# A change to a kernel

A Trainium2 kernel in Tile for eight cores. Each change is traced through the code before it is run; then its result is given, and at the end why.

## The inputs

From the reference program:

~~~python
kernel_name = 'mk_adaln_d1_jaxref_r8_3ce4e8'
_drawn_inputs = setup_float32
def setup_float32(seed: int=0):
    np.random.seed(seed)
    _w = jnp.asarray
    def _L0_attn_setup():
        import jax, jax.numpy as jnp
        import numpy as np
        B, S, D = (4, 256, 128)
        H = 16
        HD = D // H
        key = jax.random.key(0)
        ks = jax.random.split(key, 5)
        x = jax.random.normal(ks[0], (B, S, D), dtype=jnp.float32)
        w_qkv = jax.random.normal(ks[1], (3 * D, D), dtype=jnp.float32) * (1.0 / np.sqrt(D))
        b_qkv = jax.random.normal(ks[2], (3 * D,), dtype=jnp.float32) * 0.01
        w_out = jax.random.normal(ks[3], (D, D), dtype=jnp.float32) * (1.0 / np.sqrt(D))
        b_out = jax.random.normal(ks[4], (D,), dtype=jnp.float32) * 0.01
        return {'x': x, 'w_qkv': w_qkv, 'b_qkv': b_qkv, 'w_out': w_out, 'b_out': b_out}
    _L0_attn_in = _L0_attn_setup()
    def _L0_ffn_setup():
        import jax, jax.numpy as jnp
        import numpy as np
        import math
        DMODEL = 128
        DFF = 512
        NUM_EXPERTS = 8
        TOPK = 2
        CAP_FACTOR = 1.25
        EPS = 1.1920929e-07
        def _trunc_normal(key, shape, fan_in, scale=1.0):
            std = scale * (1.0 / fan_in) ** 0.5
            return jax.random.truncated_normal(key, -2.0, 2.0, shape, jnp.float32) * std
        key = jax.random.key(0)
        ks = jax.random.split(key, 5)
        return {'x': jax.random.normal(ks[0], (2, 256, DMODEL), jnp.float32), 'router_weight': _trunc_normal(ks[1], (NUM_EXPERTS, DMODEL), DMODEL), 'ff_pre_act_weight': _trunc_normal(ks[2], (NUM_EXPERTS, DFF, DMODEL), DMODEL), 'gate_weight': _trunc_normal(ks[3], (NUM_EXPERTS, DFF, DMODEL), DMODEL), 'ff_post_act_weight': _trunc_normal(ks[4], (NUM_EXPERTS, DMODEL, DFF), DFF)}
    _L0_ffn_in = _L0_ffn_setup()
    _L0_c = _w((lambda *s: np.random.randn(*s).astype(np.float32) * 0.05)(4, 128))
    _L0_wmod = _w((lambda *s: np.random.randn(*s).astype(np.float32) * 0.05)(128, 6 * 128) * 128 ** (-0.5))
    _d = {'L0_attn_x': _L0_attn_in['x'], 'L0_attn_w_qkv': _L0_attn_in['w_qkv'], 'L0_attn_b_qkv': _L0_attn_in['b_qkv'], 'L0_attn_w_out': _L0_attn_in['w_out'], 'L0_attn_b_out': _L0_attn_in['b_out'], 'L0_ffn_router_weight': _L0_ffn_in['router_weight'], 'L0_ffn_ff_pre_act_weight': _L0_ffn_in['ff_pre_act_weight'], 'L0_ffn_gate_weight': _L0_ffn_in['gate_weight'], 'L0_ffn_ff_post_act_weight': _L0_ffn_in['ff_post_act_weight'], 'L0_c': _L0_c, 'L0_wmod': _L0_wmod}
    _x0 = _d['L0_attn_x']
    _d['L0_attn_x'] = jax.random.normal(jax.random.fold_in(jax.random.key(0), 1), (4, 1024, 128), dtype=_x0.dtype)
    del _x0
    return _d
def setup_float32(seed=0):
    import zlib
    import numpy as np
    out = dict(_drawn_inputs(seed))
    spreads = {}
    factors = {'L0_attn_b_qkv': 8.0, 'L0_attn_b_out': 8.0}
    for name, (base, spread) in spreads.items():
        noise = np.random.default_rng([zlib.crc32(name.encode()), seed]).standard_normal(out[name].shape)
        drawn = base * np.exp(spread * noise) if base else spread * noise
        out[name] = jnp.asarray(drawn.astype(out[name].dtype))
    for name, factor in factors.items():
        out[name] = (out[name] * factor).astype(out[name].dtype)
    return out
def setup_inputs():
    return {k: jnp.asarray(v).astype(jnp.bfloat16) for k, v in setup_float32(0).items()}
~~~

## The kernel

This version passes the check below. Parts that the changes do not touch are left out, as marked.

~~~python
import contextlib
import numpy as np
import ml_dtypes
import concourse.bass as bass
import concourse.tile as tile
from concourse import mybir
from concourse.kernels.custom_comms.mesh import tile_mesh_allgather_device
F32 = mybir.dt.float32
BF = mybir.dt.bfloat16
ALU = mybir.AluOpType
ACTF = mybir.ActivationFunctionType
AX = mybir.AxisListType
GROUPS = [list(range(8))]
ALLC = ("core_a", "core_b", "hbm")
NEG = -1.0e30
CAP = 64
def input_shard_spec():
    return {
        "L0_attn_x": (("core_a", "core_b"), None, None),
        "L0_c": (("core_a", "core_b"), None),
        "L0_ffn_ff_pre_act_weight": (ALLC, None, None),
        "L0_ffn_gate_weight": (ALLC, None, None),
        "L0_ffn_ff_post_act_weight": (ALLC, None, None),
    }
def _consts():
    ident = np.eye(128, dtype=np.float32)
    tri = np.triu(np.ones((128, 128), np.float32), 1)
    iota = np.tile(np.arange(1, CAP + 1, dtype=np.float32)[None, :], (128, 1))
# ... lines 29 to 46 left out
def _slow_consts():
# ... lines 48 to 53 left out
    lower = np.tile(np.tril(np.ones((8, 8), np.float32), -1).reshape(1, 64), (128, 1))
# ... lines 55 to 67 left out
def kernel(tc, ins, outs):
# ... lines 69 to 88 left out
    wd_d = nc.dram_tensor("wscratch", [128, 8, 32], F32)
    with (
        contextlib.ExitStack() as stack,
        tc.tile_pool(name="const", bufs=1) as cp,
        tc.tile_pool(name="work", bufs=2) as wp,
        tc.tile_pool(name="small", bufs=3) as sp,
        tc.tile_pool(name="pp", bufs=4) as ppool,
        tc.tile_pool(name="psS", bufs=2, space=bass.MemoryType.PSUM) as psS,
        tc.tile_pool(name="psG", bufs=1, space=bass.MemoryType.PSUM) as psG,
        tc.tile_pool(name="psY", bufs=1, space=bass.MemoryType.PSUM) as psY,
        tc.tile_pool(name="psM", bufs=1, space=bass.MemoryType.PSUM) as psM,
    ):
        dum = cp.tile([128, 1], F32, name="dum")
        half = cp.tile([128, 1], F32, name="half")
        xt = cp.tile([128, 8, 128], BF, name="xt")
        xn = x_d[0].rearrange("(j t) d -> t j d", t=128)
        cc_ = cp.tile([128, 1], BF, name="ccol")
        wmod = cp.tile([128, 768], BF, name="wmod")
        cs0 = cp.tile([128, 144], BF, name="cs0")
        cs1 = cp.tile([128, 320], BF, name="cs1")
        ident, hm16 = cs0[:, 0:128], cs0[:, 128:144]
        tri, iota1, ones = cs1[:, 0:128], cs1[:, 128:192], cs1[:, 192:320]
        wq_n = cp.tile([128, 3, 128], BF, name="wq_n")
        bq = cp.tile([128, 4], BF, name="bq")
        cper = cp.tile([128, 256], BF, name="cper")
        perm, mk128 = cper[:, 0:128], cper[:, 128:256]
        we_n = cp.tile([128, 3, 512], BF, name="we_n")
        xv2 = x_d[0].rearrange("(m q t) d -> t q m d", t=2, q=128)
        xo = cp.tile([128, 4, 128], BF, name="xo")
        wo_n = cp.tile([128, 128], BF, name="wo_n")
        rw_n = cp.tile([8, 128], BF, name="rw_n")
        V = cp.tile([128, 8, 16, 9], BF, name="V")
        mine = [cp.tile([128, 128], BF, name=f"mine{i}") for i in range(4)]
        every = [cp.tile([128, 8, 128], BF, name=f"every{i}") for i in range(4)]
        wmine = cp.tile([128, 1536], BF, name="wmine")
        wall = cp.tile([128, 8, 1536], BF, name="wall")
        mhalf = half[:]
        ok = cp.tile([128, 4, 40], BF, name="ok")
        stat = cp.tile([128, 16], BF, name="stat")
        statall = cp.tile([128, 8, 16], BF, name="statall")
        flag = cp.tile([128, 1], mybir.dt.int32, name="flag")
        cc = stack.enter_context(tc.collective(replica_groups=GROUPS, shared_outs=[wall[:], statall[:]] + [t[:] for t in every], sems=6))
        wsem, gsem, *osem = cc.sems
        ET = mybir.EngineType
# ... lines 133 to 138 left out
        wz = cp.tile([128, 512], BF, name="wz")
        nc.vector.memset(wz[:], 0.0)
        def warm(k, n=512):
            wt = psS.tile([128, 2, 512], F32, name="warm", tag="S")
            for _ in range(k):
                nc.tensor.matmul(wt[:, 0, 0:n], lhsT=wz[:, 0:128], rhs=wz[:, 0:n], start=True, stop=True, skip_group_check=True)
# ... lines 145 to 169 left out
        st = cp.tile([128, 8, 6], F32, name="st1")
        mv = cp.tile([128, 8, 2], F32, name="mv1")
        rstd = cp.tile([128, 8], F32, name="rstd1")
        ve = cp.tile([128, 8], F32, name="ve1")
        xh = cp.tile([128, 8, 128], BF, name="xh")
        hT = cp.tile([128, 8, 128], BF, name="hT")
        QT = cp.tile([128, 512], BF, name="QT")
        KT = cp.tile([128, 1024], BF, name="KT")
        Qb = cp.tile([128, 4, 16, 128], BF, name="Qb")
        wT = cp.tile([128, 3, 128], BF, name="wT")
        mod = cp.tile([128, 8], F32, name="mod")
        oc = cp.tile([128, 2], F32, name="oc")
        qb = cp.tile([128, 2], F32, name="qb")
        gg = cp.tile([128, 2], F32, name="gg")
        hm = cp.tile([128, 16, 128], BF, name="hm_x")
        def gg_chain():
            sgn = sp.tile([128, 2], F32, name="sgn")
            gv = mod[:, 2:6:3]
            nc.vector.tensor_scalar(sgn[:], gv, 0.0, 2.0, ALU.is_ge, ALU.mult)
            nc.vector.tensor_scalar(sgn[:], sgn[:], -1.0, None, ALU.add)
            nc.vector.tensor_tensor(gg[:], gv, sgn[:], ALU.mult)
            nc.vector.scalar_tensor_tensor(gg[:], gg[:], 0.25, sgn[:], ALU.max, ALU.mult)
        def ln_stats(a, b):
            for j in range(a, b):
                nc.vector.bn_stats(st[:, j], xt[:, j])
            for j in range(a, b):
                nc.vector.bn_aggr(mv[:, j], st[:, j])
            nc.vector.tensor_scalar(ve[:, a:b], mv[:, a:b, 1], 1e-5, None, ALU.add)
            nc.gpsimd.tensor_tensor(rstd[:, a:b], ve[:, a:b], mhalf.to_broadcast([128, b - a]), ALU.pow)
        def ln_xh(a, b):
            for j in range(a, b):
                nc.vector.tensor_scalar(xh[:, j], xt[:, j], mv[:, j, 0:1], rstd[:, j : j + 1], ALU.subtract, ALU.mult)
        def perm_mm(tp, a, b):
            for j in range(a, b):
                nc.tensor.matmul(tp[:, (j - a) * 128 : (j - a + 1) * 128], lhsT=xh[:, j], rhs=perm, start=True, stop=True, skip_group_check=True)
        def q_mm(ps, i):
            nc.tensor.matmul(ps[:, 0:128], lhsT=wT[:, 0], rhs=hT[:, 2 * i : 2 * i + 2, 0:64], start=True, stop=True, skip_group_check=True)
        def qb_mul(eng, i, a, b):
            eng.tensor_tensor(Qb[:, i, a:b], QT[:, i * 128 : (i + 1) * 128].unsqueeze(1).to_broadcast([128, b - a, 128]), hm[:, a:b], ALU.mult)
        def v_evac(eng, ps, a, b):
            o, n = V[:, a:b, :, 0:8], ps.rearrange("p (j h e) -> p j h e", j=b - a, h=16)
            if eng is nc.scalar:
                eng.activation(o, n, ACTF.Copy)
            else:
                eng.tensor_copy(o, n)
        th = sp.tile([128, 1], F32, name="cth")
        nc.scalar.activation(th[:], cc_[:], ACTF.Tanh, scale=0.5)
        ln_stats(0, 2)
        th2 = sp.tile([128, 1], F32, name="cth2")
        nc.vector.tensor_scalar(th2[:], th[:], 0.5, 0.5, ALU.mult, ALU.add)
        sc = sp.tile([128, 1], BF, name="csil")
        nc.vector.tensor_tensor(sc[:], th2[:], cc_[:], ALU.mult)
        modp = psM.tile([128, 512], F32, name="m", tag="m")
        tpw = psG.tile([128, 1024], BF, name="tpw", tag="g")
# ... lines 224 to 237 left out
        Pd = [cp.tile([128, 2, 512], BF, name=f"Pd{n}") for n in range(4)]
        P0 = [cp.tile([128, 2, 512], BF, name=f"P0{n}") for n in range(3)]
        for t in P0:
            nc.gpsimd.memset(t[:, :, 0:64], 0.0)
            nc.gpsimd.memset(t[:, :, 256:320], 0.0)
        nc.gpsimd.memset(V[:, :, :, 8:9], 1.0)
        warm(1, 128)
        ps0 = psS.tile([128, 1024], F32, name="ps0", tag="S")
        ps1 = psS.tile([128, 1024], F32, name="ps1", tag="S")
        perm_mm(ps0, 0, 2)
        nc.scalar.activation(hT[:, 0:2].rearrange("p a b -> p (a b)"), ps0[:, 0:256], ACTF.Identity, bias=mod[:, 0:1], scale=oc[:, 0:1])
        nc.scalar.activation(hm[:, 8:12], hm16[:, 8:12].unsqueeze(2).to_broadcast([128, 4, 128]), ACTF.Copy)
        nc.tensor.matmul(ps1[:, 0:512], lhsT=wz[:, 0:128], rhs=wz[:], start=True, stop=True, skip_group_check=True)
        q_mm(ps1[:, 0:128], 0)
        nc.tensor.matmul(ps1[:, 512:768], lhsT=wT[:, 1], rhs=hT[:, 0:2].rearrange("p a b -> p (a b)"), start=True, stop=True, skip_group_check=True)
        for j in range(2):
            nc.tensor.matmul(ps0[:, 512 + j * 128 : 640 + j * 128], lhsT=hT[:, j], rhs=wT[:, 2], start=True, stop=True, skip_group_check=True)
        nc.scalar.activation(QT[:, 0:128], ps1[:, 0:128], ACTF.Identity, bias=qb[:, 0:1], scale=8.0 ** -0.5)
        nc.vector.tensor_scalar(KT[:, 0:256], ps1[:, 512:768], qb[:, 1:2], None, ALU.add)
        qb_mul(nc.vector, 0, 0, 4)
        nc.scalar.activation(hm[:, 12:16], hm16[:, 12:16].unsqueeze(2).to_broadcast([128, 4, 128]), ACTF.Copy)
        v_evac(nc.scalar, ps0[:, 512:768], 0, 2)
        for z in range(1, 4):
            qb_mul(nc.vector, 0, 4 * z, 4 * z + 4)
        ln_xh(2, 4)
        for t in Pd:
            nc.gpsimd.memset(t[:, :, 0:64], 0.0)
        woT = cp.tile([128, 136], BF, name="woT")
        rwT = woT[:, 128:136]
        dgs = cp.tile([128, 128], BF, name="dgs")
        gbb = cp.tile([128, 128], F32, name="gbb")
        rwo = cp.tile([128, 16], BF, name="rwo")
        cst = cp.tile([128, 8], F32, name="cst")
        def prep(a, b, tiles, late):
            n = b - a
            if late:
                ln_stats(a, b)
                yield 1, False, False
                ln_xh(a, b)
            ps = psG.tile([128, 512], F32, name="psx", tag="g")
            perm_mm(ps, a, b)
            o = hT[:, a:b].rearrange("p a b -> p (a b)")
            if late:
                yield 1, False, False
            nc.scalar.activation(o, ps[:, 0 : n * 128], ACTF.Identity, bias=mod[:, 0:1], scale=oc[:, 0:1])
            yield 1, False, False
            nt = len(tiles) * 128
            psv = psG.tile([128, 512], F32, name="psv", tag="p")
            psq = psv[:, 256:512]
            for t, i in enumerate(tiles):
                q_mm(psq[:, t * 128 : t * 128 + 128], i)
            nc.tensor.matmul(ps[:, 0 : n * 128], lhsT=wT[:, 1], rhs=o, start=True, stop=True, skip_group_check=True)
            for j in range(a, b):
                nc.tensor.matmul(psv[:, (j - a) * 128 : 128 + (j - a) * 128], lhsT=hT[:, j], rhs=wT[:, 2], start=True, stop=True, skip_group_check=True)
            yield 1, False, False
            q0 = tiles[0] * 128
            nc.scalar.activation(QT[:, q0 : q0 + nt], psq[:, 0:nt], ACTF.Identity, bias=qb[:, 0:1], scale=8.0 ** -0.5)
            nc.vector.tensor_scalar(KT[:, a * 128 : b * 128], ps[:, 0 : n * 128], qb[:, 1:2], None, ALU.add)
            v_evac(nc.scalar, psv[:, 0 : n * 128], a, b)
            if tiles[0] == 3:
                add(qb3(), 1)
            elif late:
                qb_mul(nc.vector, 2, 0, 4)
                qb_mul(nc.gpsimd, 2, 8, 12)
                yield 1, False, False
                qb_mul(nc.vector, 2, 4, 8)
                qb_mul(nc.gpsimd, 2, 12, 16)
                add(preps[3])
            else:
                for z in range(4):
                    qb_mul(nc.vector, tiles[0], 4 * z, 4 * z + 4)
                add(preps[2])
        def qb3():
            qb_mul(nc.gpsimd, 3, 0, 4)
            qb_mul(nc.vector, 3, 8, 12)
            yield 1, False, False
            qb_mul(nc.gpsimd, 3, 4, 8)
            yield 1, False, False
            qb_mul(nc.vector, 3, 12, 16)
            yield 1, False, False
        def misc_setup():
            wo_s = cp.tile([128, 128], BF, name="wo_s")
            nc.vector.tensor_scalar(wo_s[:], wo_n[:], gg[:, 0:1], None, ALU.mult)
            dg = cp.tile([128, 128], BF, name="dg")
            nc.vector.tensor_scalar(dg[:], ident, gg[:, 1:2], None, ALU.mult)
            bog = sp.tile([128, 2], F32, name="bog")
            nc.vector.tensor_tensor(bog[:, 0:1], bq[:, 3:4], gg[:, 0:1], ALU.mult)
            yield 1, True, False
            tp = psM.tile([128, 1024], BF, name="m", tag="m")
# ... lines 327 to 332 left out
            bcp = psM.tile([128, 512], F32, name="m", tag="m")
# ... lines 334 to 342 left out
        def weights():
            for m in range(3):
                yield 0, True, False
                tp = psM.tile([128, 1024], BF, name="m", tag="m")
                for c in range(4):
                    nc.tensor.transpose(tp[:, c * 128 : (c + 1) * 128], we_n[:, m, c * 128 : (c + 1) * 128], ident)
                yield 1, False, True
                nc.scalar.activation(wmine[:, m * 512 : (m + 1) * 512], tp[:, 0:512], ACTF.Copy)
            yield 1, False, False
            cc.remote_dma_broadcast_einops(wall[:], wmine[:], remote_sem=wsem, repeat="R p f -> S p R f")
            cc.wait_inc(wsem, 16, acquire=[wall[:]], expected_ns=9000)
            yield 1, False, False
# ... lines 355 to 403 left out
        def ydum(k):
            nc.tensor.matmul(ybank[:, 144 : 144 + k], lhsT=wz[:, 0:128], rhs=wz[:, 0:k], start=False, stop=True, skip_group_check=True)
        def emit_qk(u):
            i, pieces = u[0], u[1]
            S = psS.tile([128, 2, 512], F32, name="Sc", tag="S")
# ... lines 409 to 421 left out
        def emit_exp(u, S):
            pt = u[2]
            if pt is None:
                pt = ppool.tile([128, 2, 512], BF, name="Pf")
            nc.scalar.activation(u[3](pt), u[3](S), ACTF.Exp)
            return pt
        def emit_mask(u, pt):
            for (eng, sl, m_) in u[4]:
                eng.tensor_tensor(sl(pt), sl(pt), m_, ALU.mult)
        def emit_pv(u, pt, y, first):
            for (bk, col, h, j, qo, w) in u[1]:
                nc.tensor.matmul(
                    y[:, h, :], lhsT=pt[:, bk, col + w - 128 : col + w], rhs=V[:, j, h, :],
                    start=first, stop=True, skip_group_check=True,
                )
                first = False
        def post(i, y):
            def mt(dt=F32):
                if i == 3:
                    z = psS.tile([128, 1024 if dt == F32 else 2048], dt, name="mS", tag="S")
                    return z
                return psM.tile([128, 512 if dt == F32 else 1024], dt, name="m", tag="m")
            hold = i < 3
            wm = warm
            def ok_d():
                nc.gpsimd.tensor_scalar(ok[:, i, 0:16], rD[:], 1e-30, None, ALU.is_ge)
                nc.gpsimd.tensor_scalar(ok[:, i, 16:32], rD[:], 1e25, None, ALU.is_le)
            def ok_m():
                nc.gpsimd.tensor_scalar(ok[:, i, 32:40], pm[:], float(CAP), None, ALU.is_le)
                nc.gpsimd.tensor_tensor(stat[:, 0:8], stat[:, 0:8], M[:], ALU.add)
            if i == 3:
                rD = sp.tile([128, 16], F32, name="rD")
                nc.vector.reciprocal(rD[:], y[:, :, 8])
                yn = wp.tile([128, 16, 8], BF, name="yn")
# ... lines 456 to 462 left out
                yT = wp.tile([128, 128], BF, name="yT")
# ... lines 464 to 469 left out
                x1 = wp.tile([128, 128], F32, name="x1")
                nc.vector.tensor_tensor(x1[:], xo[:, i], po[:, 0:128], ALU.add)
                st2 = sp.tile([128, 6], F32, name="st2")
                nc.vector.bn_stats(st2[:], x1[:])
                mv2 = sp.tile([128, 2], F32, name="mv2")
                nc.vector.bn_aggr(mv2[:], st2[:])
                xc = wp.tile([128, 128], BF, name="xc")
                nc.vector.tensor_scalar(xc[:], x1[:], mv2[:, 0:1], None, ALU.subtract)
                ve2 = sp.tile([128, 1], F32, name="ve2")
                nc.vector.tensor_scalar(ve2[:], mv2[:, 1:2], 1e-5, None, ALU.add)
                rs = sp.tile([128, 1], F32, name="rs2")
# ... lines 481 to 485 left out
                xcT = wp.tile([128, 128], BF, name="xcT")
# ... lines 487 to 490 left out
                xh2 = wp.tile([128, 128], BF, name="xh2")
                lg = sp.tile([128, 8], F32, name="lg3")
                nc.vector.scalar_tensor_tensor(lg[:], pl[:, 0:8], rs[:], cst[:], ALU.mult, ALU.add)
                pl = lg
                m8 = sp.tile([128, 8], F32, name="m8")
                nc.vector.max(m8[:], pl[:, 0:8])
                M = sp.tile([128, 8], BF, name="M")
                nc.vector.tensor_scalar(M[:], pl[:, 0:8], m8[:, 1:2], None, ALU.is_ge)
                nh = sp.tile([128, 1], F32, name="nh")
                nc.vector.tensor_scalar(nh[:], m8[:, 1:2], -0.5, None, ALU.mult)
                E1 = sp.tile([128, 8], F32, name="E1")
# ... lines 502 to 508 left out
                T = sp.tile([128, 1], F32, name="T")
                nc.scalar.activation(T[:], m8[:, 0:1], ACTF.Tanh, bias=nh[:], scale=0.5)
                pm = sp.tile([128, 8], BF, name="pm")
                nc.vector.scalar_tensor_tensor(pm[:], pp[:, 0:8], 1.0, M[:], ALU.add, ALU.mult)
                ok_m()
                P = wp.tile([128, 8, CAP], BF, name="P")
# ... lines 515 to 518 left out
                w2 = sp.tile([128, 1], F32, name="w2")
                nc.vector.tensor_scalar(w2[:], T[:], -0.5, 0.5, ALU.mult, ALU.add)
                A = sp.tile([128, 8], F32, name="A")
                nc.vector.tensor_scalar(A[:], E1[:], T[:], w2[:], ALU.mult, ALU.add)
                W = sp.tile([128, 8], BF, name="W")
                nc.vector.tensor_tensor(W[:], A[:], M[:], ALU.mult)
                Pw = wp.tile([128, 8, CAP], BF, name="Pw")
                nc.gpsimd.tensor_tensor(Pw[:], P[:], W[:].unsqueeze(2).to_broadcast([128, 8, CAP]), ALU.mult)
                hG = wp.tile([128, 8, CAP], BF, name="hG")
# ... lines 528 to 532 left out
                PT = wp.tile([128, 4, 128], BF, name="PT")
                def pw_t():
                    tp = psY.tile([128, 1024], BF, name="y")
                    for kk in range(4):
                        nc.tensor.transpose(tp[:, kk * 128 : (kk + 1) * 128], Pw[:, 2 * kk : 2 * kk + 2].rearrange("p a b -> p (a b)"), ident)
                    return tp
                yield 1, False, False
            else:
                rD = sp.tile([128, 16], F32, name="rD")
                nc.vector.reciprocal(rD[:], y[:, :, 8])
                yn = wp.tile([128, 16, 8], BF, name="yn")
# ... lines 544 to 550 left out
                yT = wp.tile([128, 128], BF, name="yT")
# ... lines 552 to 556 left out
                x1 = wp.tile([128, 128], F32, name="x1")
                nc.vector.tensor_tensor(x1[:], xo[:, i], po[:, 0:128], ALU.add)
                st2 = sp.tile([128, 6], F32, name="st2")
                nc.vector.bn_stats(st2[:], x1[:])
                mv2 = sp.tile([128, 2], F32, name="mv2")
                nc.vector.bn_aggr(mv2[:], st2[:])
                ve2 = sp.tile([128, 1], F32, name="ve2")
                nc.vector.tensor_scalar(ve2[:], mv2[:, 1:2], 1e-5, None, ALU.add)
                rs = sp.tile([128, 1], F32, name="rs2")
                nc.gpsimd.tensor_tensor(rs[:], ve2[:], mhalf, ALU.pow)
                yield 1, hold, False
                xh2 = wp.tile([128, 128], BF, name="xh2")
# ... lines 569 to 572 left out
                h2T = wp.tile([128, 128], BF, name="h2T")
                nc.vector.tensor_scalar(h2T[:], tp[:, 0:128], oc[:, 1:2], mod[:, 3:4], ALU.mult, ALU.add)
                pl = mt()
                nc.tensor.matmul(pl[:, 0:8], lhsT=h2T[:], rhs=rwT, start=True, stop=True)
                yield 1, False, hold
                m8 = sp.tile([128, 8], F32, name="m8")
                nc.vector.max(m8[:], pl[:, 0:8])
                M = sp.tile([128, 8], BF, name="M")
                nc.vector.tensor_scalar(M[:], pl[:, 0:8], m8[:, 1:2], None, ALU.is_ge)
                nh = sp.tile([128, 1], F32, name="nh")
                nc.vector.tensor_scalar(nh[:], m8[:, 1:2], -0.5, None, ALU.mult)
                E1 = sp.tile([128, 8], F32, name="E1")
                nc.vector.tensor_scalar(E1[:], pl[:, 0:8], m8[:, 0:1], None, ALU.is_equal)
                pp = mt()
                nc.tensor.matmul(pp[:, 0:8], lhsT=tri, rhs=M[:], start=True, stop=True)
                yield 1, False, hold
                T = sp.tile([128, 1], F32, name="T")
                nc.scalar.activation(T[:], m8[:, 0:1], ACTF.Tanh, bias=nh[:], scale=0.5)
                pm = sp.tile([128, 8], BF, name="pm")
                nc.vector.scalar_tensor_tensor(pm[:], pp[:, 0:8], 1.0, M[:], ALU.add, ALU.mult)
                P = wp.tile([128, 8, CAP], BF, name="P")
                nc.vector.tensor_tensor(P[:], pm[:].unsqueeze(2).to_broadcast([128, 8, CAP]), iota1.unsqueeze(1).to_broadcast([128, 8, CAP]), ALU.is_equal)
                pg = mt()
                nc.tensor.matmul(pg[:, 0:512], lhsT=xh2[:], rhs=P[:].rearrange("p a b -> p (a b)"), start=True, stop=True)
                w2 = sp.tile([128, 1], F32, name="w2")
                nc.vector.tensor_scalar(w2[:], T[:], -0.5, 0.5, ALU.mult, ALU.add)
                A = sp.tile([128, 8], F32, name="A")
                nc.vector.tensor_scalar(A[:], E1[:], T[:], w2[:], ALU.mult, ALU.add)
                W = sp.tile([128, 8], BF, name="W")
                nc.vector.tensor_tensor(W[:], A[:], M[:], ALU.mult)
                Pw = wp.tile([128, 8, CAP], BF, name="Pw")
                nc.gpsimd.tensor_tensor(Pw[:], P[:], W[:].unsqueeze(2).to_broadcast([128, 8, CAP]), ALU.mult)
                yield 1, False, hold
                hG = wp.tile([128, 8, CAP], BF, name="hG")
                nc.scalar.activation(hG[:].rearrange("p a b -> p (a b)"), pg[:, 0:512], ACTF.Identity, bias=mod[:, 3:4], scale=oc[:, 1:2])
                tp = mt(BF)
                for kk in range(4):
                    nc.tensor.transpose(tp[:, kk * 128 : (kk + 1) * 128], Pw[:, 2 * kk : 2 * kk + 2].rearrange("p a b -> p (a b)"), ident)
                yield 1, False, hold
                PT = wp.tile([128, 4, 128], BF, name="PT")
                nc.vector.tensor_copy(PT[:].rearrange("p a b -> p (a b)"), tp[:, 0:512])
# ... lines 614 to 619 left out
            def gp_mm(k):
                if i == 3 and k == 2:
                    g_ = psG.tile([128, 512], F32, name="gg_", tag="g")
                    p_ = psG.tile([128, 512], F32, name="gp_", tag="p")
                    gps[k] = (g_[:], p_[:])
                elif i == 3:
                    gt = psS.tile([128, 2, 512], F32, name="gt", tag="S")
                    gps[k] = (gt[:, 0], gt[:, 1])
                else:
                    g_ = psM.tile([128, 512], F32, name="m", tag="m") if k % 2 else psG.tile([128, 512], F32, name="gg_", tag="g")
                    p_ = psG.tile([128, 512], F32, name="gp_", tag="p")
                    gps[k] = (g_[:], p_[:])
                for m in (0, 1):
                    for e in range(2):
                        for c in range(4):
                            o = (c * 2 + e) * CAP
                            nc.tensor.matmul(
                                gps[k][m][:, o : o + CAP],
                                lhsT=wall[:, 2 * k + e, m * 512 + c * 128 : m * 512 + (c + 1) * 128],
                                rhs=hG[:, 2 * k + e], start=True, stop=True, skip_group_check=True,
                            )
            def silu(k):
                t = wp.tile([128, 512], BF, name="tanh")
                a = wp.tile([128, 4, 2, CAP], BF, name=f"a{k}")
                acts.append(a)
                if tail[0]:
                    if i == 2:
                        v = wp.tile([128, 512], BF, name="v")
                        nc.scalar.activation(v[:], gps[k][1], ACTF.Copy)
                        nc.scalar.activation(t[:], gps[k][0], ACTF.Silu)
                        ts[k] = (t, v, None)
                        return
                    nc.scalar.activation(t[:], gps[k][0], ACTF.Silu)
                    nc.vector.tensor_tensor(a[:].rearrange("p a b c -> p (a b c)"), gps[k][1], t[:], ALU.mult)
                    return
                v = wp.tile([128, 512], BF, name="v")
                nc.vector.tensor_scalar(v[:], gps[k][1], 0.5, None, ALU.mult)
                nc.scalar.activation(t[:], gps[k][0], ACTF.Tanh, scale=0.5)
                ts[k] = (t, v)
            def glu(k):
                if k not in ts:
                    return
                t, v = ts[k][:2]
                if len(ts[k]) == 3:
                    nc.vector.tensor_tensor(acts[k][:].rearrange("p a b c -> p (a b c)"), v[:], t[:], ALU.mult)
                    return
                u = wp.tile([128, 512], BF, name="u")
                nc.vector.scalar_tensor_tensor(u[:], t[:], 1.0, gps[k][0], ALU.add, ALU.mult)
                eng = nc.vector if k == 3 else nc.gpsimd
                eng.tensor_tensor(acts[k][:].rearrange("p a b c -> p (a b c)"), v[:], u[:], ALU.mult)
            def pe_mm(k):
                for e in range(2):
                    for c in range(4):
                        nc.tensor.matmul(
                            pe[64 * e : 64 * e + 64, k], lhsT=acts[k][:, c, e],
                            rhs=wall[:, 2 * k + e, 1024 + c * 128 : 1024 + (c + 1) * 128],
                            start=(k == (2 if i == 3 and k >= 2 else 0) and c == 0), stop=(c == 3), skip_group_check=True,
                        )
            gp_mm(0)
            if i == 3:
                gp_mm(1)
                eo = wp.tile([128, 4, 128], BF, name="eo")
                def fin(k, pb):
                    nc.vector.tensor_tensor(eo[:, k : k + 2], pb, gbb[:].unsqueeze(1).to_broadcast([128, 2, 128]), ALU.mult)
                def fin_mm(k):
                    for kk in (k, k + 1):
                        nc.tensor.matmul(pf[:, 0:128], lhsT=PT[:, kk], rhs=eo[:, kk], start=(kk == 0), stop=(kk == 3))
                v4 = lambda t: t.rearrange("p (a b) -> p a b", a=4)
                silu(0)
# ... lines 689 to 693 left out
                pe_t = psM.tile([128, 512], F32, name="m", tag="m")
# ... lines 695 to 697 left out
                silu(3)
                nc.vector.tensor_copy(PT[:].rearrange("p a b -> p (a b)"), pwt[:, 0:512])
                yield 1, False, False
                pf = psY.tile([128, 512], F32, name="y")[:]
                pe_2 = psS.tile([128, 2, 512], F32, name="pe2", tag="S")
# ... lines 703 to 708 left out
                fin_mm(2)
                nc.vector.tensor_tensor(mine[i][:], pf[:, 0:128], x1[:], ALU.add)
            else:
                ffn[0] += 1
                yield 1, False, hold
                for k in range(4):
                    if tail[0] and k:
                        silu(k)
                        yield 1, False, hold
                        glu(k - 1)
                        if k < 3:
                            gp_mm(k + 1)
                            silu(k + 1)
                        yield 1, False, hold
                        if k == 1:
                            glu(1)
                            yield 1, False, hold
                            gp_mm(3)
                            glu(2)
                            silu(3)
                            yield 1, False, hold
                        elif k == 2:
                            glu(2)
                            yield 1, False, hold
                        break
                    if k:
                        glu(k - 1)
                    silu(k)
                    if k < 3:
                        gp_mm(k + 1)
                    yield 1, False, hold
                pe_t = psG.tile([128, 512], F32, name="pe", tag="p")
                pe = pe_t[:].rearrange("p (a b) -> p a b", a=4)
# ... lines 742 to 748 left out
            if i < 3:
                if not tail[0]:
                    yield 1, False, False
                eo = wp.tile([128, 4, 128], BF, name="eo")
                nc.scalar.activation(eo[:], pe, ACTF.Copy)
                yield 1, False, False
                if tail[0]:
                    pf = psY.tile([128, 512], F32, name="y")[:]
                else:
                    pf = psG.tile([128, 512], F32, name="pf", tag="g")[:]
                for k in range(4):
                    nc.tensor.matmul(pf[:, 0:128], lhsT=PT[:, k], rhs=eo[:, k], start=(k == 0), stop=(k == 3))
                fg = wp.tile([128, 128], F32, name="fg")
                if tail[0]:
                    pfs = wp.tile([128, 128], F32, name="pfs")
                    nc.scalar.activation(pfs[:], pf[:, 0:128], ACTF.Copy)
                    yield 1, False, False
                    nc.gpsimd.tensor_tensor(fg[:], pfs[:], gbb[:], ALU.mult)
                    nc.gpsimd.tensor_tensor(mine[i][:], x1[:], fg[:], ALU.add)
                else:
                    yield 1, False, False
                    nc.vector.tensor_tensor(fg[:], pf[:, 0:128], gbb[:], ALU.mult)
                    nc.vector.tensor_tensor(mine[i][:], x1[:], fg[:], ALU.add)
                    yield 1, False, False
            cc.remote_dma_broadcast_einops(every[i][:], mine[i][:], remote_sem=osem[i], repeat="R p f -> S p R f")
            cc.wait_inc(osem[i], 16, acquire=[every[i][:]], expected_ns=3000)
            nc.sync.dma_start(out=ov[i], in_=every[i][:].rearrange("p (b h) d -> p b (h d)", h=2))
            yield 1, False, False
        lanes = []
        tail = [False]
        clock = [0]
        mlock = [None]
        def run_lanes(final=False):
            for ln in list(lanes):
                while ln in lanes and (final or ln["t"] <= clock[0]):
                    if ln["m"] and mlock[0] not in (None, ln["g"]):
                        break
                    try:
                        gap, need, hold_m = next(ln["g"])
                        if hold_m:
                            mlock[0] = ln["g"]
                        elif mlock[0] is ln["g"]:
                            mlock[0] = None
                        ln["t"], ln["m"] = clock[0] + gap, need
                    except StopIteration:
                        lanes.remove(ln)
                        if mlock[0] is ln["g"]:
                            mlock[0] = None
        def add(g, delay=0, first=False):
            lanes.insert(0 if first else len(lanes), {"g": g, "t": clock[0] + delay, "m": False})
        def drain(g):
            while any(ln["g"] is g for ln in lanes):
                run_lanes()
                clock[0] += 1
        preps = {1: prep(2, 4, [1], False), 2: prep(4, 6, [2], True), 3: prep(6, 8, [3], True)}
        add(preps[1])
        add(weights())
# ... lines 806 to 808 left out
        N = len(units)
        S = emit_qk(units[0])
        y = None
        pts = {}
        def pv(n):
            nonlocal y, ybank
            i = units[n][0]
            first = n == 0 or units[n - 1][0] != i
            if first:
                ybank = psY.tile([128, 512], F32, name="y")
                y = ybank[:, 0:144].rearrange("p (a b) -> p a b", b=9)
            emit_pv(units[n], pts.pop(n), y, first)
            if n + 1 == N or units[n + 1][0] != i:
                add(post(i, y), delay=i // 3, first=i == 2)
        for n, u in enumerate(units):
# ... lines 824 to 838 left out
            S = Sn
# ... lines 840 to 844 left out
        gt = psS.tile([128, 2, 512], F32, name="gsum", tag="S")
        nc.tensor.matmul(gt[:, 0, 0:128], lhsT=ones, rhs=statall[:].rearrange("p a b -> p (a b)"), start=True, stop=True)
        tot = sp.tile([128, 16], F32, name="tot")
        nc.vector.reduce_sum(tot[:], gt[:, 0, 0:128].rearrange("p (r s) -> p s r", s=16), axis=AX.X)
        tok = sp.tile([128, 12], F32, name="tok")
# ... lines 850 to 858 left out
        def slow():
            with tc.tile_pool(name="slow", bufs=1) as lp, tc.tile_pool(name="slow2", bufs=1) as l2:
                pid2 = nc.sync.partition_id()
                smask = lp.tile([128, 4, 1024], BF, name="smask")
                nc.sync.dma_start(out=smask[:].rearrange("p a b -> p (a b)"), in_=smask_d[bass.ds(pid2 % 2, 1)].squeeze(0))
                myidx = lp.tile([128, 4], F32, name="myidx")
                nc.sync.dma_start(out=myidx[:], in_=idx_d[bass.ds(pid2, 1)].squeeze(0))
                lower = lp.tile([128, 64], F32, name="lower")
                nc.sync.dma_start(out=lower[:], in_=lower_d[:, :])
                order = lp.tile([128, 4096], F32, name="order")
                nc.sync.dma_start(out=order[:], in_=order_d[0:1, :].to_broadcast([128, 4096]))
                yall = lp.tile([128, 64, 9], F32, name="yall")
                x1s = lp.tile([128, 4, 128], F32, name="x1s")
                h2s = lp.tile([128, 4, 128], BF, name="h2s")
                wts = lp.tile([128, 4, 8], F32, name="wts")
                wrk = lp.tile([128, 8, 4], F32, name="wrk")
                Qf = Qb[:].rearrange("p i h q -> p (i h) q")
                with tc.For_i(0, 64, 1) as n:
                    qn = l2.tile([128, 128], BF, name="qn")
                    nc.vector.tensor_copy(qn[:].unsqueeze(1), Qf[:, bass.ds(n, 1), :])
                    vn = l2.tile([128, 8, 9], BF, name="vn")
                    nc.vector.tensor_copy(vn[:].unsqueeze(2), V[:, :, bass.ds(n % 16, 1), :])
                    S = psS.tile([128, 2, 512], F32, name="Sl", tag="S")
                    for j in range(8):
                        nc.tensor.matmul(S[:, j // 4, (j % 4) * 128 : (j % 4 + 1) * 128], lhsT=qn[:], rhs=KT[:, j * 128 : (j + 1) * 128], start=True, stop=True, skip_group_check=True)
                    Sm = l2.tile([128, 1024], F32, name="Sm", tag="b4")
                    nc.vector.tensor_tensor(Sm[:].unsqueeze(1), S[:].rearrange("p a b -> p (a b)").unsqueeze(1), smask[:, bass.ds(n // 16, 1), :], ALU.add)
                    mx = l2.tile([128, 1], F32, name="mx")
                    nc.vector.reduce_max(mx[:], Sm[:], axis=AX.X)
                    nc.vector.tensor_scalar(Sm[:], Sm[:], mx[:], None, ALU.subtract)
                    Pb = l2.tile([128, 1024], BF, name="Pb", tag="b2")
                    nc.scalar.activation(Pb[:], Sm[:], ACTF.Exp)
                    tp = psG.tile([128, 1024], BF, name="tpl", tag="g")
                    for j in range(8):
                        nc.tensor.transpose(tp[:, j * 128 : (j + 1) * 128], Pb[:, j * 128 : (j + 1) * 128], ident)
                    Pt = l2.tile([128, 1024], BF, name="Pt")
                    nc.vector.tensor_copy(Pt[:], tp[:])
                    yp = psM.tile([128, 512], F32, name="m", tag="m")
# ... lines 897 to 899 left out
                with tc.For_i(0, 4, 1) as i:
                    yi = l2.tile([128, 16, 9], F32, name="yi")
                    nc.vector.tensor_copy(yi[:].unsqueeze(1), yall[:].rearrange("p (i h) e -> p i h e", i=4)[:, bass.ds(i, 1)])
                    rD = l2.tile([128, 16], F32, name="rDl")
                    nc.vector.reciprocal(rD[:], yi[:, :, 8])
                    yn = l2.tile([128, 16, 8], BF, name="ynl")
                    nc.vector.tensor_tensor(yn[:], yi[:, :, 0:8], rD[:].unsqueeze(2).to_broadcast([128, 16, 8]), ALU.mult)
                    tp = psG.tile([128, 1024], BF, name="tpl", tag="g")
                    nc.tensor.transpose(tp[:, 0:128], yn[:].rearrange("p a b -> p (a b)"), ident)
                    yT = l2.tile([128, 128], BF, name="yTl")
                    nc.vector.tensor_copy(yT[:], tp[:, 0:128])
                    po = psM.tile([128, 512], F32, name="m", tag="m")
                    nc.tensor.matmul(po[:, 0:128], lhsT=ones, rhs=dgs[:], start=True, stop=False)
                    nc.tensor.matmul(po[:, 0:128], lhsT=yT[:], rhs=woT[:, 0:128], start=False, stop=True)
                    xi = l2.tile([128, 128], F32, name="xi")
                    nc.vector.tensor_tensor(xi[:].unsqueeze(1), xo[:, bass.ds(i, 1), :], po[:, 0:128].unsqueeze(1), ALU.add)
                    nc.vector.tensor_copy(x1s[:, bass.ds(i, 1), :], xi[:].unsqueeze(1))
                    st2 = l2.tile([128, 6], F32, name="st2l")
                    nc.vector.bn_stats(st2[:], xi[:])
                    mv2 = l2.tile([128, 2], F32, name="mv2l")
                    nc.vector.bn_aggr(mv2[:], st2[:])
                    ve2 = l2.tile([128, 1], F32, name="ve2l")
                    nc.vector.tensor_scalar(ve2[:], mv2[:, 1:2], 1e-5, None, ALU.add)
                    rs = l2.tile([128, 1], F32, name="rs2l")
                    nc.gpsimd.tensor_tensor(rs[:], ve2[:], mhalf, ALU.pow)
                    xh2 = l2.tile([128, 128], BF, name="xh2l")
                    nc.vector.tensor_scalar(xh2[:], xi[:], mv2[:, 0:1], rs[:], ALU.subtract, ALU.mult)
                    tp2 = psG.tile([128, 1024], BF, name="tpl", tag="g")
                    nc.tensor.transpose(tp2[:, 0:128], xh2[:], ident)
                    hi = l2.tile([128, 128], BF, name="hi")
                    nc.vector.tensor_scalar(hi[:], tp2[:, 0:128], oc[:, 1:2], mod[:, 3:4], ALU.mult, ALU.add)
                    nc.vector.tensor_copy(h2s[:, bass.ds(i, 1), :], hi[:].unsqueeze(1))
                    pl = psM.tile([128, 512], F32, name="m", tag="m")
                    nc.tensor.matmul(pl[:, 0:8], lhsT=hi[:], rhs=rwT, start=True, stop=True)
                    lg = l2.tile([128, 8], F32, name="lg")
                    nc.vector.tensor_copy(lg[:], pl[:, 0:8])
                    G = l2.tile([128, 8, 8], F32, name="Gt")
                    Q = l2.tile([128, 8, 8], F32, name="Qt")
# ... lines 938 to 943 left out
                    sel = l2.tile([128, 8], F32, name="sel")
                    nc.vector.reduce_sum(sel[:], G[:], axis=AX.X)
                    nc.vector.tensor_scalar(sel[:], sel[:], 2.0, None, ALU.is_lt)
                    mx = l2.tile([128, 1], F32, name="mxr")
                    nc.vector.reduce_max(mx[:], lg[:], axis=AX.X)
                    nc.vector.tensor_scalar(lg[:], lg[:], mx[:], None, ALU.subtract)
                    ex = l2.tile([128, 8], F32, name="exl")
                    nc.scalar.activation(ex[:], lg[:], ACTF.Exp)
                    nc.vector.tensor_tensor(ex[:], ex[:], sel[:], ALU.mult)
                    sm = l2.tile([128, 1], F32, name="smr")
# ... lines 954 to 959 left out
                wev = lp.tile([128, 8, 32], F32, name="wev")
                tile_mesh_allgather_device(tc, wev[:], wrk[:].rearrange("p a b -> p (a b)"), "R p f -> S p R f", replica_groups=GROUPS)
                wv = lp.tile([128, 8, 8, 4], F32, name="wv")
                nc.vector.tensor_copy(wv[:], wev[:].rearrange("p r (e i) -> p e r i", e=8))
                nc.sync.dma_start(out=wd_d[:, :, :], in_=wv[:].rearrange("p e r i -> p e (r i)"))
                kwT = lp.tile([128, 8, 4], F32, name="kwT")
                with tc.For_i(0, 8, 1) as e:
                    wb = lp.tile([128, 128, 32], F32, name="wb")
                    nc.sync.dma_start(out=wb[:].unsqueeze(2), in_=wd_d[:, bass.ds(e, 1), :].unsqueeze(0).to_broadcast([128, 128, 1, 32]))
                    wbf = wb[:].rearrange("p a b -> p (a b)")
                    wc = l2.tile([128, 4], F32, name="wc")
                    nc.vector.tensor_copy(wc[:].unsqueeze(1), wrk[:, bass.ds(e, 1), :])
                    rk = l2.tile([128, 4], F32, name="rk")
                    for i in range(4):
                        gb_ = lp.tile([128, 4096], BF, name="cgb", tag="big")
# ... lines 975 to 979 left out
                kw = lp.tile([128, 4, 8], F32, name="kw")
                nc.vector.tensor_tensor(kw[:], kwT[:].rearrange("p e i -> p i e"), wts[:], ALU.mult)
                ks = lp.tile([128, 4], F32, name="ks")
# ... lines 983 to 986 left out
                acc = lp.tile([128, 4, 128], F32, name="accl")
                nc.vector.memset(acc[:], 0.0)
                with tc.For_i(0, 32, 1) as n:
                    i_, e_ = bass.ds(n // 8, 1), bass.ds(n % 8, 1)
                    wn = l2.tile([128, 2048], BF, name="wn", tag="b4")
                    nc.vector.tensor_copy(wn[:, 0:1536].unsqueeze(1), wall[:, e_, :])
                    hn = l2.tile([128, 128], BF, name="hn")
                    nc.vector.tensor_copy(hn[:].unsqueeze(1), h2s[:, i_, :])
                    kn = l2.tile([128, 1], F32, name="kn")
                    nc.vector.tensor_copy(kn[:].unsqueeze(1), kw[:].rearrange("p i e -> p (i e)")[:, bass.ds(n, 1)].unsqueeze(2))
                    g_ = psG.tile([128, 512], F32, name="gg_", tag="g")
                    p_ = psG.tile([128, 512], F32, name="gp_", tag="p")
# ... lines 999 to 1001 left out
                    t = l2.tile([128, 512], F32, name="tl", tag="b2")
# ... lines 1003 to 1005 left out
                    a = l2.tile([128, 512], BF, name="al")
                    nc.vector.tensor_tensor(a[:], t[:], p_[:], ALU.mult)
                    po = psM.tile([128, 512], F32, name="m", tag="m")
# ... lines 1009 to 1012 left out
                mine_s = lp.tile([128, 4, 128], BF, name="mine_s")
                nc.vector.tensor_tensor(mine_s[:], acc[:], x1s[:], ALU.add)
                es = lp.tile([128, 4096], BF, name="cgb", tag="big")[:].rearrange("p (r f) -> p r f", r=8)
# ... lines 1016 to 1023 left out
~~~

## The check

Each version is built for the chip and then run in the instruction-level simulator with its race detector on. The run must end, and the outputs must be finite and agree with the reference within bounds. A version can fail by a data race, a semaphore race, a deadlock, NaN or inf, wrong values, a read of memory that it has not written, or a refusal by the build. The simulator fills memory that was never written with NaN and refuses most reads of bytes that still belong to an earlier tile. Tile gives a tile its slot at its first write; tiles of one tag take their slots in the order in which the code first writes them, while other ready work may be reordered; a deadlock over slots is found when the kernel is built. The race detector takes semaphore waits and drains, with what follows from them, as order. Queue order serves between TensorE's matmuls and transposes, except in the row-tile case below; on another engine it does not order a compute instruction's write after an earlier compute instruction's read, whatever the distance. It also counts as data races, when nothing orders them, two engines on one PSUM bank and 32-partition quadrant, reads included; two matmuls from different row tiles of one tiling mode into one bank and quadrant; and two Pool instructions in which different Q7 cores both read or both write the same 16 partitions, the cores being counted from each operand's start partition. A wait on an engine's compute instruction covers its earlier compute instructions. Most reads of SBUF or PSUM bytes last written under another tensor's name are refused, padding included.

## Change 1, to the kernel above

~~~diff
--- before.py
+++ after.py
@@ -271,9 +271,13 @@
         def prep(a, b, tiles, late):
             n = b - a
             if late:
-                ln_stats(a, b)
-                yield 1, False, False
-                ln_xh(a, b)
+                if a == 4:
+                    ln_stats(4, 8)
+                    yield 1, False, False
+                    ln_xh(a, b)
+                else:
+                    ln_xh(a, b)
+                    yield 1, False, False
             ps = psG.tile([128, 512], F32, name="psx", tag="g")
             perm_mm(ps, a, b)
             o = hT[:, a:b].rearrange("p a b -> p (a b)")
@@ -605,12 +609,8 @@
                 yield 1, False, hold
                 hG = wp.tile([128, 8, CAP], BF, name="hG")
                 nc.scalar.activation(hG[:].rearrange("p a b -> p (a b)"), pg[:, 0:512], ACTF.Identity, bias=mod[:, 3:4], scale=oc[:, 1:2])
-                tp = mt(BF)
-                for kk in range(4):
-                    nc.tensor.transpose(tp[:, kk * 128 : (kk + 1) * 128], Pw[:, 2 * kk : 2 * kk + 2].rearrange("p a b -> p (a b)"), ident)
                 yield 1, False, hold
                 PT = wp.tile([128, 4, 128], BF, name="PT")
-                nc.vector.tensor_copy(PT[:].rearrange("p a b -> p (a b)"), tp[:, 0:512])
             if i < 3:
                 ok_d()
                 ok_m()
@@ -675,6 +675,8 @@
                             rhs=wall[:, 2 * k + e, 1024 + c * 128 : 1024 + (c + 1) * 128],
                             start=(k == (2 if i == 3 and k >= 2 else 0) and c == 0), stop=(c == 3), skip_group_check=True,
                         )
+            while any(ln["g"] in preps.values() for ln in lanes):
+                yield 1, False, hold
             gp_mm(0)
             if i == 3:
                 gp_mm(1)
@@ -710,7 +712,11 @@
                 nc.vector.tensor_tensor(mine[i][:], pf[:, 0:128], x1[:], ALU.add)
             else:
                 ffn[0] += 1
+                tp = mt(BF)
+                for kk in range(4):
+                    nc.tensor.transpose(tp[:, kk * 128 : (kk + 1) * 128], Pw[:, 2 * kk : 2 * kk + 2].rearrange("p a b -> p (a b)"), ident)
                 yield 1, False, hold
+                nc.vector.tensor_copy(PT[:].rearrange("p a b -> p (a b)"), tp[:, 0:512])
                 for k in range(4):
                     if tail[0] and k:
                         silu(k)
@@ -759,17 +765,15 @@
                 for k in range(4):
                     nc.tensor.matmul(pf[:, 0:128], lhsT=PT[:, k], rhs=eo[:, k], start=(k == 0), stop=(k == 3))
                 fg = wp.tile([128, 128], F32, name="fg")
+                pfs = wp.tile([128, 128], F32, name="pfs")
                 if tail[0]:
-                    pfs = wp.tile([128, 128], F32, name="pfs")
                     nc.scalar.activation(pfs[:], pf[:, 0:128], ACTF.Copy)
                     yield 1, False, False
-                    nc.gpsimd.tensor_tensor(fg[:], pfs[:], gbb[:], ALU.mult)
-                    nc.gpsimd.tensor_tensor(mine[i][:], x1[:], fg[:], ALU.add)
                 else:
                     yield 1, False, False
-                    nc.vector.tensor_tensor(fg[:], pf[:, 0:128], gbb[:], ALU.mult)
-                    nc.vector.tensor_tensor(mine[i][:], x1[:], fg[:], ALU.add)
-                    yield 1, False, False
+                    nc.scalar.activation(pfs[:], pf[:, 0:128], ACTF.Copy)
+                nc.gpsimd.tensor_tensor(fg[:], pfs[:], gbb[:], ALU.mult)
+                nc.gpsimd.tensor_tensor(mine[i][:], x1[:], fg[:], ALU.add)
             cc.remote_dma_broadcast_einops(every[i][:], mine[i][:], remote_sem=osem[i], repeat="R p f -> S p R f")
             cc.wait_inc(osem[i], 16, acquire=[every[i][:]], expected_ns=3000)
             nc.sync.dma_start(out=ov[i], in_=every[i][:].rearrange("p (b h) d -> p b (h d)", h=2))
~~~

### Trace

1. Hunks, in order.
 - Hunk 1, `prep`: for `a == 4` the statistics call becomes `ln_stats(4, 8)`. For `a == 6` it disappears, and `ln_xh` comes before the yield. Touches `st`, `mv`, `ve`, `rstd`, `xh`.
 - Hunk 2, `post` for i < 3: the four `Pw` transposes and the `PT` copy are removed. The `PT` tile() call and both yields stay. Touches psM tag "m".
 - Hunk 3: a `while` loop before `gp_mm(0)` yields as long as a prep generator is in `lanes`. Touches psG tags "g" and "p" only through order.
 - Hunk 4: the transposes come back after `gp_mm(0)` and `ffn[0] += 1`. The `PT` copy comes after the yield.
 - Hunk 5: off the tail, `pf` is now evacuated by ScalarE into `pfs`, and GpSimd does both final operations. The last yield of that branch is gone.

2. Does prep 3 read statistics that nobody wrote? `preps[2]` is `prep(4, 6, [2], True)`, so it runs `ln_stats(4, 8)`: `bn_stats` and `bn_aggr` for j = 4, 5, 6, 7, then `ve[:, 4:8]`, then `rstd[:, 4:8]` with `mhalf.to_broadcast([128, 4])`. Output and both inputs of the power are [128, 4] in SBUF, legal on GpSimd. `preps[3]` is `prep(6, 8, [3], True)` and reads `mv[:, 6:8]` and `rstd[:, 6:8]`. It enters the lanes only at `add(preps[3])`, at the end of prep 2, so in program order the writes precede the reads. Tile makes the GpSimd-to-VectorE wait from those accesses. `xt[:, 6:8]` is now read earlier; its load is in omitted lines, and Tile orders a read after a load that was issued before it. prep 2 starts only once prep 1 ends, well after the setup code that already reads `xt[:, 0:4]`. Only an unseen late load of the rest could disturb this, and no printed line suggests one.

3. Are prep 3's yields kept? Before: stats, yield, `ln_xh` and `perm_mm`, yield, activation. After: `ln_xh`, yield, `perm_mm`, yield, activation. The count is the same, and psG "g" is still first written after the first yield.

4. Can the new `while` spin for ever? It tests `ln["g"] in preps.values()`; generators compare by identity. Each yield is `1, False, hold`. In `run_lanes` the lane's `t` becomes clock + 1, so in an ordinary pass it leaves after one trip and other lanes run. For i < 3 the yield keeps `mlock`. All prep yields are `1, False, False`, so `ln["m"]` is False for them and the line `if ln["m"] and mlock[0] not in (None, ln["g"])` never stops a prep. Thus every prep ends in a bounded number of clocks.

5. What about `run_lanes(final=True)`, where `final or ...` makes one lane run without leaving? A spinning post ahead of a live prep would then never return at build time. Prep 1 has four yields from clock 0, prep 2 has five or six, prep 3 four, so all are gone by about clock 16. Tile 3's units need K blocks 6 and 7 and Q tile 3, which prep 3 emits, so prep 3 must be finished before the units end or the passing code would read unwritten `KT`. The final drain therefore finds no prep. Is there a gap between preps in which the test is falsely empty? prep 1 calls `add(preps[2])` before it stops, and prep 2 likewise adds prep 3, so the chain stays visible.

6. Does holding `mlock` longer starve a lane whose output post 0 needs? `weights()` takes "m" three times and must emit the broadcast of `wall` before `gp_mm(0)`. It starts at clock 0, while post 0 takes the lock only after tile 0's units. The loop moves `gp_mm(0)` later, never earlier, and the lock was already held up to there. `misc_setup` feeds `woT` and `rwT`, which post 0 reads before the loop. Its start is in omitted lines, and the change does not move that need.

7. Slots in "g" and "p" (one each). `prep` writes `ps` in "g", reads it, and writes it again with the K matmul some yields later. A `gg_` first written in between would wait for `ps` while the K matmul sits behind it on TensorE. The loop removes that interleaving: while post 0 reaches `gp_mm(0)`, no prep is live. After it, no prep starts.

8. Slot "m" (one). Old order: `pg`, `hG` activation, `tp`, `PT` copy, later `gp_mm(1)` into "m". New order: `pg`, `hG` activation reads it and frees it; `gp_mm(0)` takes "g" and "p"; `tp = mt(BF)` takes "m"; yield with the lock; `PT` copy; then k = 0: `silu(0)` and `gp_mm(1)`, whose k % 2 = 1 takes "m". The copy is emitted before that matmul and waits only for transposes that wait only for `hG` and `Pw`. No cycle arises for i = 0, 1 or 2; in tail mode k = 0 also goes through the ordinary branch. `tp` is rebound, but its earlier tile was already consumed into `h2T`.

9. `PT` and `Pw` lifetimes. `PT` is created by tile() before its first write, which is the moved copy; its first read is the `pf` matmul, after the whole FFN. `Pw` lives a little longer: its last reader is the transpose after `gp_mm(0)`. With two slots, tile i + 2's `Pw` waits for tile i's transposes. Post 1 cannot pass the "m" lock while post 0 holds it, and post 2's `Pw` comes after its own lock, so those transposes are emitted long before.

10. Hunk 5 operands. `pfs` is [128, 128] F32 in `wp`, the same name and tag the tail path already uses; no space is added. ScalarE reads PSUM and writes SBUF, as allowed. GpSimd must not touch PSUM (the Trainium skill, PSUM page): its inputs are `pfs`, `gbb`, `x1`, `fg`, all SBUF. `fg` is written and read by the same core's own partitions, and Tile adds the wait. `pf` in "g" is released by the ScalarE copy; the copy waits for the four accumulating matmuls, so no engine shares that bank at once.

11. Removed yield: `mine[i]` is followed at once by the broadcast. The tail path already places the broadcast directly after the GpSimd add, and Tile tracks `mine[i]` as its source. `osem[i]` is used once per i, with its `wait_inc` of 16 unchanged, so no second increment meets the wait.

12. Could the post delay upset post 1 or 2? Post 0 waits a few clocks at most; `x1`, `yn` and `eo` have two slots and posts are serialised by the lock. Post 1's own `gp_mm(0)` comes several yields after post 0 gives the lock up, while post 0's `pe` and `pf` need only a few. In values nothing changes: same statistics, same transpose, same F32 product and sum.

13. Forecast: no fault found. The riskiest new access is `tp` in the single "m" slot after `gp_mm(0)`; it is closed by `nc.vector.tensor_copy(PT[:]...` standing before the k loop's `gp_mm(1)`. The remaining doubt is the lane timing in omitted lines. The version is expected to pass.

Verdict before the run: it passes the check (chance of passing: 83 in 100).

### Result

The version passed the check.

## Why change 1 passed

A near version deadlocked:

~~~text
concourse.bass_interp.DeadlockException: Deadlock detected!
Tile gg__745 (needed by I-747, InstMatmult from kernel.py::633) is waiting for a slot of tag 'g' of pool 'psG' (bufs=1); all of that tag's slots are held by psx_697.
If the tiles on a line above must be live at the same time, raise bufs= for their tag or give some of them another tag.
Core 0, ins I-748, InstMatmult from kernel.py::633 deadlocked waiting for instruction I-747, InstMatmult from kernel.py::633 to start in instruction I-748
Core 0, ins I-749, InstMatmult from kernel.py::633 deadlocked waiting for instruction I-748, InstMatmult from kernel.py::633 to start in instruction I-749
[cut]
~~~

From that version to this one:

~~~diff
--- before.py
+++ after.py
@@ -272,8 +272,11 @@
             n = b - a
             if late:
-                ln_stats(a, b)
-                yield 1, False, False
-                ln_xh(a, b)
-                yield 1, False, False
+                if a == 4:
+                    ln_stats(4, 8)
+                    yield 1, False, False
+                    ln_xh(a, b)
+                else:
+                    ln_xh(a, b)
+                    yield 1, False, False
             ps = psG.tile([128, 512], F32, name="psx", tag="g")
             perm_mm(ps, a, b)
@@ -673,4 +676,6 @@
                             start=(k == (2 if i == 3 and k >= 2 else 0) and c == 0), stop=(c == 3), skip_group_check=True,
                         )
+            while any(ln["g"] in preps.values() for ln in lanes):
+                yield 1, False, hold
             gp_mm(0)
             if i == 3:
~~~

Tag "g" of `psG` has one slot, and `prep` keeps `psx` in it across yields: `perm_mm(ps, a, b)` writes it, the K matmul rewrites it in a later step, and the `KT` evacuation reads it a step after that. If post 0 emits `gp_mm(0)` inside that span, `gg_` waits for the slot. The matmuls behind it wait with it, while a use that must end before `psx` is freed is still to come, likely the K matmul, queued behind `gg_` on TensorE.

That is the near version's message: `gg__745` needs tag 'g', held by `psx_697`. It names no prep and no post; likely a late prep and post 0. The near version had two yields around `ln_xh` in every late prep, one more than the earlier kernel, so the preps ended later, and no guard.

The passing version drops the extra yield, moves prep 3's statistics into prep 2 and adds `while any(ln["g"] in preps.values() for ln in lanes)` before `gp_mm(0)`. Each prep adds its successor before it ends, so the test stays true until prep 3 is done, and prep yields never need the lock, so the loop ends.

The rule comes from the message and the slot discipline. In the earlier kernel only lane timing kept the two apart. Any of these edits alone: not run.

On a chip. No chip run of this version is shown, and a pass in the simulator leaves that open.

The trace in hindsight. The forecast was right. Step 7 decided it, naming the `psx`/`gg_` cycle, with steps 4 and 5 on the loop ending. Step 5 is false in "Prep 1 has four yields": with `late` false it has two. "prep 2 has five or six": five. Step 12's "posts are serialised by the lock" is false: the plain `yield 1, False, False` before and after `eo` releases it, so post 0's end may overlap post 1. Step 5's claim that prep 3 ends before the units do rested on left-out lines, as did step 2 on the `xt` loads and step 6 on `misc_setup`. Step 8's "wait only for `hG` and `Pw`" leaves out that the transposes are now emitted behind the `gp_mm(0)` matmuls on TensorE. The pass settles the doubt about lane timing for this schedule.

To carry over. When a change adds or moves a yield in a generator that holds a single-slot PSUM tile across yields, check whether another generator can first write that tag in between; a guard that waits for the holder to finish is safer than counted timing.
